# A change to a kernel

A Trainium2 kernel in Tile. Each change is traced through the code before it is run; then its result is given, and at the end why.

## The inputs

From the reference program:

~~~python
kernel_name = 'mk_adj_resnorm_d2_adj_256_4917a7'
_drawn_inputs = setup_inputs
def setup_inputs(seed: int = 0):
    np.random.seed(seed)
    _w = jnp.asarray
    def _rec_inputs():
        import jax
        import jax.numpy as jnp
        _gk = jax.random.key(seed)
        x = -0.0002928 + 1 * jax.random.normal(jax.random.fold_in(_gk, 1), (8, 2048, 256), jnp.float32)
        _a = jax.random.bernoulli(jax.random.fold_in(_gk, 2), 0.00390625, (2048, 2048))
        _a = jnp.logical_or(_a, jnp.swapaxes(_a, -1, -2))
        _a = jnp.logical_or(_a, jnp.eye(2048, dtype=bool))
        adj = _a.astype(jnp.int32)
        return x, adj
    x, adj = _rec_inputs()
    def _L0_gnn_setup():
        import jax, jax.numpy as jnp
        import numpy as np
        ALPHA = 0.2
        NEG_INF = -1000000000000.0
        key = jax.random.key(seed)
        k1, k2, k3, k4, k5 = jax.random.split(key, 5)
        B, N, C_in, C_out = (8, 2048, 256, 256)
        inp = jax.random.normal(k1, (B, N, C_in), dtype=jnp.float32)
        adj = jax.random.randint(k2, (N, N), 0, 2, dtype=jnp.int32)
        limit = 1.414 * np.sqrt(6.0 / (C_in + C_out))
        W1 = jax.random.uniform(k3, (C_in, C_out), jnp.float32, -limit, limit)
        W2 = jax.random.uniform(k4, (C_in, C_out), jnp.float32, -limit, limit)
        W3 = jax.random.uniform(k5, (C_in, C_out), jnp.float32, -limit, limit)
        return {'inp': inp, 'adj': adj, 'W1': W1, 'W2': W2, 'W3': W3}
    _L0_gnn_all = _L0_gnn_setup()
    _L0_gnn_in = {k: v for k, v in _L0_gnn_all.items() if k in ('W1', 'W2', 'W3', )}
    del _L0_gnn_all
    def _L1_gnn_setup():
        import jax, jax.numpy as jnp
        import numpy as np
        IN_DIM = 256
        OUT_DIM = 64
        NUM_HEADS = 4
        ALPHA = 0.2
        NEG_INF = -9000000000000000.0
        key = jax.random.key(seed)
        k1, k2, k3, k4 = jax.random.split(key, 4)
        B, N = (4, 2048)
        h = jax.random.normal(k1, (B, N, IN_DIM), dtype=jnp.float32)
        adj = jax.random.randint(k2, (N, N), 0, 2, dtype=jnp.int32)
        W = jax.random.normal(k3, (IN_DIM, NUM_HEADS * OUT_DIM), dtype=jnp.float32) * (1.0 / np.sqrt(IN_DIM))
        a = jax.random.normal(k4, (2 * OUT_DIM,), dtype=jnp.float32) * (1.0 / np.sqrt(2 * OUT_DIM))
        return {'h': h, 'adj': adj, 'W': W, 'a': a}
    _L1_gnn_all = _L1_gnn_setup()
    _L1_gnn_in = {k: v for k, v in _L1_gnn_all.items() if k in ('W', 'a', )}
    del _L1_gnn_all
    return {
        "x": x,
        "adj": adj,
        "L0_gnn_W1": _L0_gnn_in["W1"],
        "L0_gnn_W2": _L0_gnn_in["W2"],
        "L0_gnn_W3": _L0_gnn_in["W3"],
        "L1_gnn_W": _L1_gnn_in["W"],
        "L1_gnn_a": _L1_gnn_in["a"],
    }
def setup_inputs(seed=0):
    import zlib
    import numpy as np
    out = dict(_drawn_inputs(seed))
    spreads = {}
    factors = {}
    for name, (base, spread) in spreads.items():
        noise = np.random.default_rng([zlib.crc32(name.encode()), seed]).standard_normal(out[name].shape)
        drawn = base * np.exp(spread * noise) if base else spread * noise
        out[name] = jnp.asarray(drawn.astype(out[name].dtype))
    for name, factor in factors.items():
        out[name] = (out[name] * factor).astype(out[name].dtype)
    return out
~~~

## The kernel

This version passes the check below. Parts that the changes do not touch are left out, as marked.

~~~python
from collections import deque
from contextlib import ExitStack
import concourse.bass as bass
import concourse.tile as tile
from concourse import mybir
from concourse.bass import ts
from concourse.masks import make_identity
from concourse._compat import with_exitstack
F32 = mybir.dt.float32
BF16 = mybir.dt.bfloat16
I32 = mybir.dt.int32
I16 = mybir.dt.int16
I8 = mybir.dt.int8
AF = mybir.ActivationFunctionType
ALU = mybir.AluOpType
AX = mybir.AxisListType
PSUM = bass.MemoryType.PSUM
AT = bass.IndirectOffsetOnAxis
P = 128
ALPHA = 0.2
EPS = 1e-5
H = 4
D = 64
MASKED = -127.0
DOWN = 2.0**-60
UP = 2.0**60
LOWEST = -3.0e38
SLOTS = (38, 24, 23, 21, 20, 19, 19, 18, 17, 17, 16, 15, 15, 14, 13, 12)
CHUNK = 2
RING = 16
LEAD = 5
FAR = float(2**16)
class Weights:
    def __init__(self, nc, const, tmp, ps_tile, w1, w2, w3, wq, a, C, tag):
        KC = C // P
        self.ident = const.tile([P, P], F32, tag="ident", name=f"{tag}ident")
        make_identity(nc, self.ident)
        self.mhalf = const.tile([P, 1], F32, tag="mhalf", name=f"{tag}mhalf")
        nc.gpsimd.memset(self.mhalf, -0.5)
        self.w3 = const.tile([P, KC, C], F32, tag="w3", name=f"{tag}w3_sb")
        self.wqs = const.tile([P, KC, C + 2 * H], F32, tag="wqs", name=f"{tag}wqs")
        self.A = const.tile([P, KC, C], F32, tag="A", name=f"{tag}A")
        a_bc = const.tile([P, 2 * D], F32, tag="a_bc", name=f"{tag}a_bc")
        w12 = tmp.tile([P, 2, KC, C], F32, tag="t", name=f"{tag}w12")
# ... lines 45 to 49 left out
        self.of = nc, tmp, ps_tile, C, tag
    def products(self):
        nc, tmp, ps_tile, C, tag = self.of
        w12, a_bc = self.given
        KC = C // P
        wT = tmp.tile([P, 2, KC, C], F32, tag="t", name=f"{tag}wT")
# ... lines 56 to 75 left out
        for k in range(KC):
            for j in range(2):
                prod = tmp.tile([P, H, D], F32, tag="t", name=f"{tag}wa_{k}_{j}")
# ... lines 79 to 87 left out
    def rows_of(self, nc, const, j, C):
        self.wd = const.tile([P, C // P, P], F32, tag="wd", name="wd")
        nc.gpsimd.memset(self.wd, 0.0)
        for k in range(C // P):
            nc.vector.tensor_copy(
                self.wd[:, k, :].rearrange("p (h r) -> p h r", h=H)[:, :, 0],
                self.wqs[:, k, C + (1 - j) * H : C + (2 - j) * H],
            )
# ... lines 96 to 108 left out
):
    nc = tc.nc
    B, N, C = x.shape
    NT = N // P
    KC = C // P
    HB = B // 2
    HC = HB * C
    HG = HB * H
    HW = HC // 2
    CD = C + H
    QW = 2 * CD
    offs = [sum(SLOTS[:t]) for t in range(NT)]
    total = sum(SLOTS)
    const = ctx.enter_context(tc.tile_pool(name="const", bufs=1))
    ring = ctx.enter_context(tc.tile_pool(name="ring", bufs=RING))
    xop = ctx.enter_context(tc.tile_pool(name="xown", bufs=2))
    xrp = ctx.enter_context(tc.tile_pool(name="xres", bufs=3))
    gp = ctx.enter_context(tc.tile_pool(name="g", bufs=2))
    wp = ctx.enter_context(tc.tile_pool(name="wide", bufs=4))
    qp = ctx.enter_context(tc.tile_pool(name="q", bufs=1))
    hsp = ctx.enter_context(tc.tile_pool(name="hs", bufs=2))
    ep = ctx.enter_context(tc.tile_pool(name="e", bufs=3))
    sp = ctx.enter_context(tc.tile_pool(name="small", bufs=4))
    ps = ctx.enter_context(tc.tile_pool(name="ps", bufs=4, space=PSUM))
    psa = ctx.enter_context(tc.tile_pool(name="psa", bufs=4, space=PSUM))
    def ps_tile(name):
        return ps.tile([P, 512], F32, tag="ps", name=name)
    def acc_tile(name):
        return psa.tile([P, 512], F32, tag="acc", name=name)
    def ring_tile(name):
        return ring.tile([P, CHUNK * 2 * QW], F32, tag="ring", name=name)
    def wide_tile(name):
        return wp.tile([P, 2 * QW], F32, tag="t", name=name)
    def gather(dst, table, index):
        nc.gpsimd.indirect_dma_start(
            out=dst, out_offset=None, in_=table, in_offset=AT(ap=index, axis=0),
            bounds_check=table.shape[0] - 1, oob_is_err=False,
        )
    def scatter(group, table, index, src):
        nc.gpsimd.engine_nop()
        ins = nc.gpsimd.indirect_dma_start(
            out=table, out_offset=AT(ap=index, axis=0), in_=src, in_offset=None
        )
        tc.declare_no_dep(ins.ins, group=group, reason="no row is written twice")
        tc.add_to_no_dep_group(group, ins.ins)
# ... lines 154 to 157 left out
    own_d = [tc.dram_tile([N, HG], F32, name=f"own_{h}") for h in range(2)]
# ... lines 159 to 162 left out
    ident = w.ident
# ... lines 164 to 168 left out
    count = xrp.tile([P, N], I16, tag="xr", name="count")
    nc.gpsimd.iota(count, pattern=[[1, N]], base=1, channel_multiplier=0)
    ids = const.tile([P, NT], F32, tag="ids", name="ids")
    nc.gpsimd.iota(
        ids, pattern=[[P, NT]], base=0, channel_multiplier=1, allow_small_or_imprecise_dtypes=True
    )
    meta = hsp.tile([P, NT, 64], I32, tag="hs", name="meta")
    nc.gpsimd.memset(meta, 0)
    cap = const.tile([P, NT], F32, tag="cap", name="cap")
# ... lines 178 to 180 left out
    ones = const.tile([P, P], F32, tag="ones", name="ones")
    nc.gpsimd.memset(ones, 1.0)
    deg = const.tile([P, NT], F32, tag="deg", name="deg")
    junk = hsp.tile([P, N], BF16, tag="hs", name="junk")
    def numbered(v):
        nc.vector.scalar_tensor_tensor(v, v.bitcast(I32), 0.0, count, ALU.is_gt, ALU.mult)
# ... lines 187 to 194 left out
    key = const.tile([P, NT], F32, tag="key", name="key")
    nc.vector.scalar_tensor_tensor(key, deg, float(N), ids, ALU.mult, ALU.subtract)
    nkey = const.tile([P, NT], F32, tag="nkey", name="nkey")
# ... lines 198 to 210 left out
    rank = const.tile([P, NT], F32, tag="rank", name="rank")
    ranki = const.tile([P, NT], I32, tag="ranki", name="ranki")
    sign = const.tile([P, NT // 2], F32, tag="sign", name="sign")
# ... lines 214 to 234 left out
    metas = wp.tile([P, NT, 64], I32, tag="t", name="metas")
    nc.scalar.dma_start(metas, meta_d.rearrange("(t p) n -> p t n", p=P))
    order = const.tile([P, NT], I32, tag="order", name="order")
    nc.vector.tensor_copy(order, metas[:, :, 0])
    degs = const.tile([P, NT], F32, tag="degs", name="degs")
    nc.vector.tensor_copy(degs, metas[:, :, 1])
    orderR = const.tile([P, NT, 2], I32, tag="orderR", name="orderR")
    orderP = const.tile([P, NT, 2], I32, tag="orderP", name="orderP")
    half = const.tile([P, NT, 2], F32, tag="half", name="half")
    oidx = const.tile([P, 2, 2, NT, 2], I32, tag="oidx", name="oidx")
    idx = const.tile([P, total], I32, tag="idx", name="idx")
    idx2 = const.tile([P, 2, SLOTS[0]], I32, tag="idx2", name="idx2")
    neg = const.tile([P, total], F32, tag="neg", name="neg")
# ... lines 248 to 251 left out
    for r in range(2):
        nc.vector.tensor_scalar(half[:, 0, r : r + 1], ids[:, 0:1], 0.0, float(r), ALU.mult, ALU.add)
    meta_r = meta_d.rearrange("(t r p) n -> p t r n", r=2, p=64)
    for c in range(2):
        nc.scalar.dma_start(orderR[64 * c : 64 * c + 64], meta_r[:, :, :, 0])
    for r in range(2):
        nc.vector.tensor_copy(orderR[:, 0, r : r + 1], order[:, 0:1])
    nc.vector.scalar_tensor_tensor(orderP, orderR, 2.0, half, ALU.mult, ALU.add)
    setup.__exit__(None, None, None)
    ctx.enter_context(tc.manual_schedule(engines={mybir.EngineType.Pool}))
    def checks():
        worst = wide_tile("worst")[:, :P]
        nc.gpsimd.memset(worst, 0.0)
        bad = const.tile([P, 2 * NT], F32, tag="bad", name="bad")
# ... lines 266 to 272 left out
        most = const.tile([P, 1], F32, tag="most", name="most")
# ... lines 274 to 283 left out
    def layernorm(y, dst, name):
        st = sp.tile([P, HB, nc.vector.BN_STATS_DIM], F32, tag="st", name=f"st_{name}", bufs=2)
        mv = sp.tile([P, HB, nc.vector.BN_AGGR_DIM], F32, tag="mv", name=f"mv_{name}")
# ... lines 287 to 291 left out
        rstd = sp.tile([P, HB], F32, tag="rstd", name=f"rstd_{name}")
        nc.gpsimd.tensor_scalar_add(rstd, mv[:, :, 1], EPS)
        nc.gpsimd.tensor_tensor(rstd, rstd, w.mhalf.to_broadcast([P, HB]), ALU.pow)
        nmr = sp.tile([P, HB], F32, tag="nmr", name=f"nmr_{name}")
# ... lines 296 to 305 left out
    def transposed(src, name, dst):
        for i in range(2):
            pt = ps_tile(f"ps_t_{name}_{i}")
            for j in range(4):
                nc.tensor.transpose(pt[:, ts(j, P)], src[:, ts(4 * i + j, P)], ident)
            yield
            nc.scalar.copy(dst[:, ts(i, 512)], pt)
        yield
# ... lines 314 to 328 left out
    class Unit:
        def __init__(self, layer, h, t):
            self.layer, self.h, self.t = layer, h, t
            self.K = SLOTS[t]
            self.name = f"{layer}_{h}_{t}"
            wide = self.K <= RING * CHUNK * 3 // 4
            self.parts = [(0, HB, None)] if wide else [(2 * q, 2, q) for q in range(2)]
            self.chunks = [[] for _ in self.parts]
            self.p = [None] * len(self.parts)
            self.ready = False
    scored, tabled = [0], [0]
# ... lines 340 to 344 left out
    def chunk_job(u, i, c):
        b0, nb, q = u.parts[i]
        size = CHUNK * HB // nb
        n = min(size, u.K - c * size)
        r = ring_tile(f"s_{u.name}_{i}_{c}")
        table = (xg, qg)[u.layer][u.h]
        w_ = table.shape[1] * nb // HB
        rows = r[:, : size * w_].rearrange("p (s w) -> p s w", s=size)
        table = table[:, :] if q is None else table.rearrange("n (q c) -> (n q) c", q=2)
        for s in range(n):
            k = c * size + s
            o = offs[u.t] + k
            gather(rows[:, s, :], table, idx[:, o : o + 1] if q is None else idx2[:, q, k : k + 1])
        u.chunks[i].append((rows, n, clock[0]))
    def pump():
        while jobs and credits[0] > 0 and jobs[0][0]():
            credits[0] -= 1
            jobs.popleft()[1]()
    listed = [False] * NT
    loaded = {}
    def list_job(t):
        r = ring_tile(f"nb_{t}")[:, :N]
        if t in up[:3]:
            gather(r.bitcast(I32), adj, order[:, t : t + 1])
        else:
            gather(r, edges[:, :], order[:, t : t + 1])
        loaded[t] = r
    def neighbours(t):
        K, o = SLOTS[t], offs[t]
# ... lines 374 to 379 left out
        m = sp.tile([P, 40], F32, tag="m", name=f"m_{t}")
# ... lines 381 to 388 left out
        far = sp.tile([P, 40], F32, tag="far", name=f"far_{t}", bufs=2)[:, :K]
# ... lines 390 to 393 left out
        if t == 0:
            for q in range(2):
                nc.vector.tensor_scalar(
                    idx2[:, q, :], idx[:, :K], 2.0, float(q), ALU.mult, ALU.add
                )
        listed[t] = True
    def before0(u):
        xo = xop.tile([P, HC], F32, tag="xo", name=f"xo_{u.name}")
        gather(xo, xg[u.h][:, :], order[:, u.t : u.t + 1])
        u.xr = xrp.tile([P, 2, HW], F32, tag="xr", name=f"xr_{u.name}")
        if u.t == 0:
            nc.sync.dma_start(u.xr.rearrange("p r c -> p (r c)"), xo)
        else:
            for r in range(2):
                for c in range(2):
                    nc.sync.dma_start(
                        u.xr[64 * c : 64 * c + 64, r, :], xo[64 * r : 64 * r + 64, ts(c, HW)]
                    )
        for _ in range(4):
            yield
        xT = wide_tile(f"xT_{u.name}")
        yield from transposed(xo, f"x_{u.name}", xT)
        while scored[0] < u.index - 1:
            yield
        u.g = gp.tile([P, HC], F32, tag="g", name=f"g_{u.name}")
        yield from projected(
            xT, w.A, f"g_{u.name}", lambda i, pp: nc.scalar.copy(u.g[:, ts(i, 512)], pp)
        )
        u.ready = True
    def logits0(u):
        while not u.ready:
            yield 0
        for i, (b0, nb, q) in enumerate(u.parts):
            n, K, o = f"{u.name}_{i}", u.K, offs[u.t]
            size = CHUNK * HB // nb
            e = ep.tile([P, nb, K], F32, tag="e", name=f"e_{n}")
            for k in range(K):
                c, s = divmod(k, size)
                while len(u.chunks[i]) <= c:
                    yield 0
                while clock[0] < u.chunks[i][c][2] + 3:
                    yield 0
                rows = u.chunks[i][c][0]
                for b in range(nb):
                    jt = sp.tile([P, C], BF16, tag="j", name=f"j_{n}_{k}_{b}", bufs=1)
                    nc.vector.tensor_tensor_reduce(
                        out=jt,
                        in0=rows[:, s, ts(b, C)],
                        in1=u.g[:, ts(b0 + b, C)],
                        scale=1.0,
                        scalar=0.0,
                        op0=ALU.mult,
                        op1=ALU.add,
                        accum_out=e[:, b, k : k + 1],
                    )
                yield nb / HB
            p = e
            wide = [P, nb, K]
            nc.vector.scalar_tensor_tensor(p, e, ALPHA, e, ALU.mult, ALU.max)
            nc.vector.tensor_tensor(
                p, p, neg[:, o : o + K].unsqueeze(1).to_broadcast(wide), ALU.add
            )
            m = sp.tile([P, nb], F32, tag="m0", name=f"m0_{n}")
            nc.vector.tensor_reduce(m, p, AX.X, ALU.max)
            nc.vector.tensor_tensor(p, p, m.unsqueeze(2).to_broadcast(wide), ALU.subtract)
            nc.scalar.activation(p, p, AF.Exp)
            yield 0
            sm = sp.tile([P, nb], F32, tag="s0", name=f"s0_{n}")
            nc.vector.tensor_reduce(sm, p, AX.X, ALU.add)
            nc.vector.reciprocal(sm, sm)
            nc.vector.tensor_tensor(p, p, sm.unsqueeze(2).to_broadcast(wide), ALU.mult)
            u.p[i] = p
            yield 0
    def add_slot(u, acc, i, k, rows, s):
        b0, nb, q = u.parts[i]
        w_ = (C, CD)[u.layer]
        for c in range(nb // 2):
            for r in range(2):
                rr = slice(64 * r, 64 * r + 64)
                bank, part = (r, c) if q is None else (q, r)
                nc.tensor.matmul(
                    acc[bank][64 * part : 64 * part + 64, :],
                    lhsT=ident[rr, rr],
                    rhs=rows[rr, s, c * 2 * w_ : (c + 1) * 2 * w_].rearrange(
                        "p (j w) -> p j w", j=2
                    )[:, :, :C],
                    start=(k == 0),
                    stop=(k == u.K - 1),
                    tile_position=(64 * r, 64 * part),
                )
    def sums0(u):
        acc = None
        for i, (b0, nb, q) in enumerate(u.parts):
            while u.p[i] is None:
                yield 0
            size = CHUNK * HB // nb
            if acc is None:
                acc = [acc_tile(f"acc_{u.name}_{r}") for r in range(2)]
            for k in range(u.K):
                c, s = divmod(k, size)
                rows, n, _ = u.chunks[i][c]
                for b in range(nb):
                    v = rows[:, s, ts(b, C)]
                    nc.scalar.activation(v, v, AF.Copy, scale=u.p[i][:, b, k : k + 1])
                while evictions:
                    evictions.popleft()()
                add_slot(u, acc, i, k, rows, s)
                if s == n - 1:
                    credits[0] += 1
                yield nb / HB
        def evict():
            u.hs = hsp.tile([P, HC], F32, tag="hs", name=f"hs_{u.name}")
            for r in range(2):
                nc.scalar.copy(u.hs[:, ts(r, HW)], acc[r])
        evictions.append(evict)
    def after0(u):
        h, t, n = u.h, u.t, u.name
        while evictions:
            evictions.popleft()()
        hs = u.hs
        hT = wide_tile(f"hT_{n}")
        yield from transposed(hs, f"h_{n}", hT)
        y = wide_tile(f"y0_{n}")[:, :HC]
        def residual(i, pp):
            nc.vector.scalar_tensor_tensor(
                y[:, ts(i, 512)], pp, 0.0, u.xr[:, i, :], ALU.max, ALU.add
            )
        yield from projected(hT, w.w3, f"h_{n}", residual)
        yb = y.rearrange("p (b c) -> p b c", b=HB)
        yield from layernorm(yb, yb, n)
        nc.sync.dma_start(x1s[h][ts(t, P), :], y)
        x1T = wide_tile(f"x1T_{n}")
        yield from transposed(y, f"x1_{n}", x1T)
        qrow = qp.tile([P, 2, QW], F32, tag="q", name=f"q_{n}")
        so = sp.tile([P, 2, HG // 2], F32, tag="so", name=f"so_{n}", bufs=2)
        for i in range(HB):
            r, j = divmod(i, 2)
            pq = ps_tile(f"ps_q_{n}_{i}")
            for k in range(KC):
                nc.tensor.matmul(
                    pq[:, : C + 2 * H],
                    lhsT=x1T[:, ts(i * KC + k, P)],
                    rhs=w.wqs[:, k, :],
                    start=(k == 0),
                    stop=(k == KC - 1),
                )
            yield
            nc.scalar.copy(qrow[:, r, ts(j, CD)], pq[:, :CD])
            nc.vector.tensor_copy(so[:, r, ts(j, H)], pq[:, CD : CD + H])
        if t == 0:
            nc.sync.dma_start(own_d[h][ts(t, P), :], so.rearrange("p r g -> p (r g)"))
        else:
            for c in range(2):
                nc.sync.dma_start(
                    own_d[h][ts(t, P), ts(c, HG // 2)].rearrange("(r p) g -> p r g", r=2),
                    so[64 * c : 64 * c + 64],
                )
        def store():
            for r in range(2):
                scatter(
                    f"q{h}",
                    qg[h].rearrange("n (q c) -> (n q) c", q=2),
                    orderP[:, t, r : r + 1],
                    qrow[:, r, :],
                )
            tabled[0] += 1
        late.append((clock[0] + 8, store))
    def before1(u):
        h, t = u.h, u.t
        u.own = sp.tile([P, HG], F32, tag="own", name=f"own_{u.name}")
        nc.sync.dma_start(u.own, own_d[h][ts(t, P), :])
        u.ready = True
        yield
    def logits1(u):
        while not u.ready:
            yield 0
        K, o = u.K, offs[u.t]
        for i, (b0, nb, q) in enumerate(u.parts):
            n = f"{u.name}_{i}"
            size = CHUNK * HB // nb
            groups = nb * H
            wide = [P, K, groups]
            so = u.own[:, b0 * H : b0 * H + groups].rearrange("p (b g) -> p b g", b=nb)
            e = ep.tile(wide, F32, tag="e", name=f"e_{n}")
            for c in range(-(-K // size)):
                while len(u.chunks[i]) <= c:
                    yield 0
                while clock[0] < u.chunks[i][c][2] + 5:
                    yield 0
                rows, ns, _ = u.chunks[i][c]
                nc.vector.tensor_tensor(
                    e[:, c * size : c * size + ns, :].rearrange("p s (b g) -> p s b g", b=nb),
                    rows[:, :ns, :].rearrange("p s (b w) -> p s b w", b=nb)[:, :, :, C:],
                    so.unsqueeze(1).to_broadcast([P, ns, nb, H]),
                    ALU.add,
                )
                yield ns * nb / HB
            p = e
            nc.vector.scalar_tensor_tensor(p, e, ALPHA, e, ALU.mult, ALU.max)
            nc.vector.tensor_tensor(
                p, p, neg[:, o : o + K].unsqueeze(2).to_broadcast(wide), ALU.add
            )
            yield 0
            m = sp.tile([P, HG], F32, tag="m1", name=f"m1_{n}")[:, :groups]
            nc.vector.tensor_reduce(m, p.rearrange("p k c -> p c k"), AX.X, ALU.max)
            nc.vector.tensor_tensor(p, p, m.unsqueeze(1).to_broadcast(wide), ALU.subtract)
            nc.scalar.activation(p, p, AF.Exp)
            yield 0
            yield 0
            sm = sp.tile([P, HG], F32, tag="s1", name=f"s1_{n}")[:, :groups]
            nc.vector.tensor_reduce(sm, p.rearrange("p k c -> p c k"), AX.X, ALU.add)
            nc.vector.reciprocal(sm, sm)
            pw = ps_tile(f"p_{n}")[:, : K * groups].rearrange("p (k c) -> p k c", k=K)
            nc.vector.tensor_tensor(pw, p, sm.unsqueeze(1).to_broadcast(wide), ALU.mult)
            u.p[i] = pw
            yield 0
    def sums1(u):
        u.xr = xrp.tile([P, 2, HW], F32, tag="xr", name=f"xr_{u.name}")
        nc.sync.dma_start(u.xr.rearrange("p r c -> p (r c)"), x1s[u.h][ts(u.t, P), :])
        acc = None
        while evictions:
            evictions.popleft()()
        for i, (b0, nb, q) in enumerate(u.parts):
            while u.p[i] is None:
                yield 0
            size = CHUNK * HB // nb
            if acc is None:
                acc = [acc_tile(f"acc_{u.name}_{r}") for r in range(2)]
            for c in range(-(-u.K // size)):
                rows, n, _ = u.chunks[i][c]
                k0 = c * size
                v = rows[:, :n, :].rearrange("p s (b w) -> p (s b) w", b=nb)
                v = v[:, :, :C].rearrange("p a (g d) -> p a g d", d=D)
                pv = u.p[i][:, k0 : k0 + n, :].rearrange("p k (b g) -> p (k b) g", b=nb)
                nc.vector.tensor_tensor(
                    v, v, pv.unsqueeze(3).to_broadcast([P, n * nb, H, D]), ALU.mult
                )
                for s in range(n):
                    add_slot(u, acc, i, k0 + s, rows, s)
                    if s == n - 1:
                        credits[0] += 1
                    yield nb / HB
        u.acc = acc
    def after1(u):
        h, t, n = u.h, u.t, u.name
        ex = wide_tile(f"ex_{n}")[:, :HC]
        for r in range(2):
            nc.scalar.activation(ex[:, ts(r, HW)], u.acc[r], AF.Exp)
        nc.scalar.activation(ex, ex, AF.Relu, bias=ones[:, 0:1], scale=-1.0)
        yield
        yield
        y = u.xr.rearrange("p r c -> p (r c)")
        nc.vector.tensor_tensor(y, y, ex, ALU.subtract)
        yield
        for r in range(2):
            nc.vector.scalar_tensor_tensor(
                u.xr[:, r, :], u.acc[r], 0.0, u.xr[:, r, :], ALU.max, ALU.add
            )
        yield
        o = wide_tile(f"o_{n}")[:, :HC].rearrange("p (b c) -> p b c", b=HB)
        yield from layernorm(y.rearrange("p (b c) -> p b c", b=HB), o, n)
        for r in range(2):
            for j in range(2):
                scatter(
                    "out",
                    out.rearrange("b n c -> (b n) c"),
                    oidx[:, h, j, t, r : r + 1],
                    o[:, 2 * r + j, :],
                )
            yield
# ... lines 664 to 666 left out
    for j, u in enumerate(units):
# ... lines 668 to 673 left out
        for i, (b0, nb, q) in enumerate(u.parts):
            size = CHUNK * HB // nb
            for c in range(-(-u.K // size)):
# ... lines 677 to 684 left out
    before = (before0, before1)
    logits = (logits0, logits1)
    sums = (sums0, sums1)
    after = (after0, after1)
    ahead = [0.0]
    def all_logits():
        for u in units:
            yield from logits[u.layer](u)
            scored[0] += 1
    def finish(u):
        yield from after[u.layer](u)
# ... lines 696 to 698 left out
    def tick(limit):
        pump()
        while late and late[0][0] <= clock[0]:
            late.popleft()[1]()
        for _ in range(2):
            if ahead[0] < limit:
                ahead[0] += next(stream, 0)
        for queue in queues:
            for _ in range(min(len(queue), 2)):
                if queue and next(queue[0], queue) is queue:
                    queue.popleft()
        clock[0] += 1
# ... lines 711 to 749 left out
):
    nc = tc.nc
    B, N, C = x.shape
    NT = N // P
    KC = C // P
    NCH = N // 512
    const = ctx.enter_context(tc.tile_pool(name="gconst", bufs=1))
    maskp = ctx.enter_context(tc.tile_pool(name="gmask", bufs=1))
    xp = ctx.enter_context(tc.tile_pool(name="gxrow", bufs=NT))
    widep = ctx.enter_context(tc.tile_pool(name="gwide", bufs=2 * H))
    valp = ctx.enter_context(tc.tile_pool(name="gval", bufs=1))
    tp = ctx.enter_context(tc.tile_pool(name="gt", bufs=4))
    ptp = ctx.enter_context(tc.tile_pool(name="gpT", bufs=2))
    ep = ctx.enter_context(tc.tile_pool(name="gepi", bufs=2))
    sp = ctx.enter_context(tc.tile_pool(name="gsmall", bufs=8))
    ps = ctx.enter_context(tc.tile_pool(name="gps", bufs=3, space=PSUM))
    psa = ctx.enter_context(tc.tile_pool(name="gpsa", bufs=2, space=PSUM))
    def ps_tile(name):
        return ps.tile([P, 1024], F32, tag="ps", name=name)
    def wide_tile(name):
        return widep.tile([P, N], F32, tag="wide", name=name)
# ... lines 771 to 773 left out
    ident = w.ident
    mask = maskp.tile([P, NT, N], I8, tag="mask", name="gmask")
    for it in range(NT):
        t = tp.tile([P, N], I32, tag="t", name=f"gadj_{it}")
        nc.scalar.dma_start(t, adj[ts(it, P), :])
        nc.vector.tensor_scalar(mask[:, it, :], t, 0.0, MASKED, ALU.is_le, ALU.mult)
    def batch(b):
        xrows = []
        for it in range(NT):
            t = xp.tile([P, C], F32, tag="x", name=f"gx_{it}")
            nc.sync.dma_start(t, x[b, ts(it, P), :])
            xrows.append(t)
        def transpose_rows(dst, name):
            for g in range(NT // 4):
                pt = ps_tile(f"gps_x_{name}_{g}").rearrange("p (k n) -> p k n", k=KC)
                for j in range(4):
                    for k in range(KC):
                        nc.tensor.transpose(
                            pt[:, k, ts(j, P)], xrows[4 * g + j][:, ts(k, P)], ident
                        )
                nc.vector.tensor_copy(dst[0][:, ts(g, 512)], pt[:, 0, :])
                nc.scalar.copy(dst[1][:, ts(g, 512)], pt[:, 1, :])
        def transpose_p(t, name):
            pT = ptp.tile([P, NT, P], F32, tag="pT", name=f"gpT_{name}")
            for half in range(2):
                pt = ps_tile(f"gps_t_{name}_{half}").rearrange("p (j n) -> p j n", n=P)
                for j in range(8):
                    nc.tensor.transpose(pt[:, j, :], t[:, ts(half * 8 + j, P)], ident)
                nc.scalar.copy(pT[:, ts(half, 8), :], pt)
            return pT
        def masked_max(t, it, name):
            mx = sp.tile([P, 1], F32, tag="mx", name=f"gmx_{name}")
# ... lines 806 to 815 left out
            nm = sp.tile([P, 1], F32, tag="nm", name=f"gnm_{name}")
            nc.vector.tensor_scalar_mul(nm, mx, -1.0)
            return nm
        def layernorm(y, dst, name):
            st = sp.tile([P, nc.vector.BN_STATS_DIM], F32, tag="st", name=f"gst_{name}")
            nc.vector.bn_stats(st, y)
            mv = sp.tile([P, nc.vector.BN_AGGR_DIM], F32, tag="mv", name=f"gmv_{name}")
            nc.vector.bn_aggr(mv, st)
            rstd = sp.tile([P, 1], F32, tag="rstd", name=f"grstd_{name}")
            nc.gpsimd.tensor_scalar_add(rstd, mv[:, 1:2], EPS)
            nc.gpsimd.tensor_tensor(rstd, rstd, w.mhalf, ALU.pow)
            nc.vector.tensor_scalar(dst, y, mv[:, 0:1], rstd, ALU.subtract, ALU.mult)
# ... lines 828 to 843 left out
        h3 = valp.tile([P, NT, C], F32, tag="val", name="gh3")
# ... lines 845 to 856 left out
        for it in range(NT):
            t = tp.tile([P, N], F32, tag="t", name=f"gt0_{it}")
# ... lines 859 to 872 left out
            sm = sp.tile([P, 1], F32, tag="sm0", name=f"gsm0_{it}")
            nc.scalar.activation(t, t, AF.Exp, bias=nm, accum_out=sm)
            pT = transpose_p(t, f"0_{it}")
            acc = psa.tile([P, 512], F32, tag="acc", name=f"gacc0_{it}")[:, :C]
# ... lines 877 to 880 left out
            rs = sp.tile([P, 1], F32, tag="rs0", name=f"grs0_{it}")
            nc.vector.reciprocal(rs, sm)
            u = ep.tile([P, C], F32, tag="u", name=f"gu0_{it}")
            nc.scalar.activation(u, acc, AF.Relu, scale=rs)
            y = ep.tile([P, C], F32, tag="y", name=f"gy0_{it}")
# ... lines 886 to 889 left out
        dT = tp.tile([P, N], F32, tag="t", name="gdT")
# ... lines 891 to 902 left out
        q = valp.tile([P, NT, C], F32, tag="val", name="gq")
        s = sp.tile([P, NT, H], F32, tag="s", name="gs", bufs=1)
# ... lines 905 to 925 left out
        for it in range(NT):
            sm = sp.tile([P, H], F32, tag="sm1", name=f"gsm1_{it}")
            acc = psa.tile([P, 512], F32, tag="acc", name=f"gacc1_{it}")[:, :C]
            for h in range(H):
                t = tp.tile([P, N], F32, tag="t", name=f"gt1_{it}_{h}")
# ... lines 931 to 944 left out
            rs = sp.tile([P, H], F32, tag="rs1", name=f"grs1_{it}")
            nc.vector.reciprocal(rs, sm)
            u = ep.tile([P, C], F32, tag="u", name=f"gu1_{it}")
# ... lines 948 to 953 left out
            n = ep.tile([P, C], F32, tag="n", name=f"gn_{it}")
            nc.vector.tensor_scalar_min(n, u, 0.0)
            nc.scalar.activation(n, n, AF.Exp)
            y = ep.tile([P, C], F32, tag="y", name=f"gy1_{it}")
# ... lines 958 to 975 left out
):
    nc = tc.nc
    flagp = ctx.enter_context(tc.tile_pool(name="flag", bufs=1))
    flag = flagp.tile([1, 1], I32, tag="flag", name="flag")
# ... lines 980 to 985 left out
_INS = ["x", "adj", "L0_gnn_W1", "L0_gnn_W2", "L0_gnn_W3", "L1_gnn_W", "L1_gnn_a"]
def kernel(**inputs):
# ... lines 988 to 994 left out
    for name in _INS:
        v = _np.ascontiguousarray(inputs[name])
        arrays[f"in_{name}_dram"] = v
        args.append(
            nc.dram_tensor(
# ... lines 1000 to 1002 left out
    shape = tuple(inputs["x"].shape)
    args.append(nc.dram_tensor("out_0_dram", shape, F32, kind="ExternalOutput").ap())
# ... lines 1005 to 1009 left out
~~~

## The check

Each version is built for the chip and then run in the instruction-level simulator with its race detector on. The run must end, and the outputs must be finite and agree with the reference within bounds. A version can fail by a data race, a semaphore race, a deadlock, NaN or inf, wrong values, a read of memory that it has not written, or a refusal by the build. The simulator fills memory that was never written with NaN and refuses most reads of bytes that still belong to an earlier tile. Tile gives a tile its slot at its first write; tiles of one tag take their slots in the order in which the code first writes them, while other ready work may be reordered; a deadlock over slots is found when the kernel is built.

## Change 1, to the kernel above

~~~diff
--- before.py
+++ after.py
@@ -243,19 +243,14 @@
     half = const.tile([P, NT, 2], F32, tag="half", name="half")
     oidx = const.tile([P, 2, 2, NT, 2], I32, tag="oidx", name="oidx")
     idx = const.tile([P, total], I32, tag="idx", name="idx")
-    idx2 = const.tile([P, 2, SLOTS[0]], I32, tag="idx2", name="idx2")
     neg = const.tile([P, total], F32, tag="neg", name="neg")
     nc.vector.tensor_scalar(
         half.rearrange("p t r -> p (t r)"),
         ids[:, 0:1].to_broadcast([P, 2 * NT]), 63.5, None, ALU.is_gt,
     )
-    for r in range(2):
-        nc.vector.tensor_scalar(half[:, 0, r : r + 1], ids[:, 0:1], 0.0, float(r), ALU.mult, ALU.add)
     meta_r = meta_d.rearrange("(t r p) n -> p t r n", r=2, p=64)
     for c in range(2):
         nc.scalar.dma_start(orderR[64 * c : 64 * c + 64], meta_r[:, :, :, 0])
-    for r in range(2):
-        nc.vector.tensor_copy(orderR[:, 0, r : r + 1], order[:, 0:1])
     nc.vector.scalar_tensor_tensor(orderP, orderR, 2.0, half, ALU.mult, ALU.add)
     setup.__exit__(None, None, None)
     ctx.enter_context(tc.manual_schedule(engines={mybir.EngineType.Pool}))
@@ -331,10 +326,11 @@
             self.layer, self.h, self.t = layer, h, t
             self.K = SLOTS[t]
             self.name = f"{layer}_{h}_{t}"
-            wide = self.K <= RING * CHUNK * 3 // 4
-            self.parts = [(0, HB, None)] if wide else [(2 * q, 2, q) for q in range(2)]
+            n = self.K if self.K <= RING * CHUNK * 3 // 4 else -(-self.K // 2)
+            self.parts = [(k, min(n, self.K - k)) for k in range(0, self.K, n)]
             self.chunks = [[] for _ in self.parts]
             self.p = [None] * len(self.parts)
+            self.m, self.s = [], []
             self.ready = False
     scored, tabled = [0], [0]
     evictions = deque()
@@ -343,18 +339,14 @@
     credits = [RING]
     jobs = deque()
     def chunk_job(u, i, c):
-        b0, nb, q = u.parts[i]
-        size = CHUNK * HB // nb
-        n = min(size, u.K - c * size)
+        k0, K = u.parts[i]
+        n = min(CHUNK, K - c * CHUNK)
         r = ring_tile(f"s_{u.name}_{i}_{c}")
         table = (xg, qg)[u.layer][u.h]
-        w_ = table.shape[1] * nb // HB
-        rows = r[:, : size * w_].rearrange("p (s w) -> p s w", s=size)
-        table = table[:, :] if q is None else table.rearrange("n (q c) -> (n q) c", q=2)
+        rows = r[:, : CHUNK * table.shape[1]].rearrange("p (s w) -> p s w", s=CHUNK)
         for s in range(n):
-            k = c * size + s
-            o = offs[u.t] + k
-            gather(rows[:, s, :], table, idx[:, o : o + 1] if q is None else idx2[:, q, k : k + 1])
+            o = offs[u.t] + k0 + c * CHUNK + s
+            gather(rows[:, s, :], table[:, :], idx[:, o : o + 1])
         u.chunks[i].append((rows, n, clock[0]))
     def pump():
         while jobs and credits[0] > 0 and jobs[0][0]():
@@ -391,24 +383,16 @@
         nc.vector.scalar_tensor_tensor(
             idx[:, o : o + K], m[:, :K], 1.0, far, ALU.subtract, ALU.add
         )
-        if t == 0:
-            for q in range(2):
-                nc.vector.tensor_scalar(
-                    idx2[:, q, :], idx[:, :K], 2.0, float(q), ALU.mult, ALU.add
-                )
         listed[t] = True
     def before0(u):
         xo = xop.tile([P, HC], F32, tag="xo", name=f"xo_{u.name}")
         gather(xo, xg[u.h][:, :], order[:, u.t : u.t + 1])
         u.xr = xrp.tile([P, 2, HW], F32, tag="xr", name=f"xr_{u.name}")
-        if u.t == 0:
-            nc.sync.dma_start(u.xr.rearrange("p r c -> p (r c)"), xo)
-        else:
-            for r in range(2):
-                for c in range(2):
-                    nc.sync.dma_start(
-                        u.xr[64 * c : 64 * c + 64, r, :], xo[64 * r : 64 * r + 64, ts(c, HW)]
-                    )
+        for r in range(2):
+            for c in range(2):
+                nc.sync.dma_start(
+                    u.xr[64 * c : 64 * c + 64, r, :], xo[64 * r : 64 * r + 64, ts(c, HW)]
+                )
         for _ in range(4):
             yield
         xT = wide_tile(f"xT_{u.name}")
@@ -423,88 +407,127 @@
     def logits0(u):
         while not u.ready:
             yield 0
-        for i, (b0, nb, q) in enumerate(u.parts):
-            n, K, o = f"{u.name}_{i}", u.K, offs[u.t]
-            size = CHUNK * HB // nb
-            e = ep.tile([P, nb, K], F32, tag="e", name=f"e_{n}")
+        for i, (k0, K) in enumerate(u.parts):
+            n, o = f"{u.name}_{i}", offs[u.t] + k0
+            e = ep.tile([P, HB, K], F32, tag="e", name=f"e_{n}")
             for k in range(K):
-                c, s = divmod(k, size)
+                c, s = divmod(k, CHUNK)
                 while len(u.chunks[i]) <= c:
                     yield 0
                 while clock[0] < u.chunks[i][c][2] + 3:
                     yield 0
                 rows = u.chunks[i][c][0]
-                for b in range(nb):
+                for b in range(HB):
                     jt = sp.tile([P, C], BF16, tag="j", name=f"j_{n}_{k}_{b}", bufs=1)
                     nc.vector.tensor_tensor_reduce(
                         out=jt,
                         in0=rows[:, s, ts(b, C)],
-                        in1=u.g[:, ts(b0 + b, C)],
+                        in1=u.g[:, ts(b, C)],
                         scale=1.0,
                         scalar=0.0,
                         op0=ALU.mult,
                         op1=ALU.add,
                         accum_out=e[:, b, k : k + 1],
                     )
-                yield nb / HB
+                yield 1
             p = e
-            wide = [P, nb, K]
+            wide = [P, HB, K]
             nc.vector.scalar_tensor_tensor(p, e, ALPHA, e, ALU.mult, ALU.max)
             nc.vector.tensor_tensor(
                 p, p, neg[:, o : o + K].unsqueeze(1).to_broadcast(wide), ALU.add
             )
-            m = sp.tile([P, nb], F32, tag="m0", name=f"m0_{n}")
+            m = sp.tile([P, HG], F32, tag="m1", name=f"m_{n}")[:, :HB]
             nc.vector.tensor_reduce(m, p, AX.X, ALU.max)
             nc.vector.tensor_tensor(p, p, m.unsqueeze(2).to_broadcast(wide), ALU.subtract)
             nc.scalar.activation(p, p, AF.Exp)
             yield 0
-            sm = sp.tile([P, nb], F32, tag="s0", name=f"s0_{n}")
+            sm = sp.tile([P, HG], F32, tag="s1", name=f"s_{n}")[:, :HB]
             nc.vector.tensor_reduce(sm, p, AX.X, ALU.add)
-            nc.vector.reciprocal(sm, sm)
-            nc.vector.tensor_tensor(p, p, sm.unsqueeze(2).to_broadcast(wide), ALU.mult)
+            if len(u.parts) == 1:
+                nc.vector.reciprocal(sm, sm)
+                nc.vector.tensor_tensor(p, p, sm.unsqueeze(2).to_broadcast(wide), ALU.mult)
+            u.m.append(m)
+            u.s.append(sm)
             u.p[i] = p
             yield 0
-    def add_slot(u, acc, i, k, rows, s):
-        b0, nb, q = u.parts[i]
-        w_ = (C, CD)[u.layer]
-        for c in range(nb // 2):
+    def shares(u, G):
+        f = sp.tile([P, 2, HG], F32, tag="f", name=f"f_{u.name}", bufs=1)[:, :, :G]
+        top = sp.tile([P, HG], F32, tag="top", name=f"top_{u.name}", bufs=1)[:, :G]
+        nc.vector.tensor_tensor(top, u.m[0], u.m[1], ALU.max)
+        for i in range(2):
+            nc.vector.tensor_tensor(f[:, i, :], u.m[i], top, ALU.subtract)
+        nc.scalar.activation(f, f, AF.Exp)
+        for i in range(2):
+            nc.vector.tensor_tensor(u.s[i], u.s[i], f[:, i, :], ALU.mult)
+        nc.vector.tensor_tensor(top, u.s[0], u.s[1], ALU.add)
+        nc.vector.reciprocal(top, top)
+        nc.vector.tensor_tensor(f, f, top.unsqueeze(1).to_broadcast([P, 2, G]), ALU.mult)
+        pf = ps_tile(f"ps_f_{u.name}")[:, : 2 * G].rearrange("p (i r g) -> p i r g", i=2, r=2)
+        for c in range(2):
             for r in range(2):
                 rr = slice(64 * r, 64 * r + 64)
-                bank, part = (r, c) if q is None else (q, r)
                 nc.tensor.matmul(
-                    acc[bank][64 * part : 64 * part + 64, :],
+                    pf[64 * c : 64 * c + 64, :, r, :],
+                    lhsT=ident[rr, rr],
+                    rhs=f[rr, :, ts(c, G // 2)],
+                    start=True,
+                    stop=True,
+                    tile_position=(64 * r, 64 * c),
+                )
+        fs = sp.tile([P, 2, 2, HG // 2], F32, tag="fs", name=f"fs_{u.name}", bufs=1)
+        fs = fs[:, :, :, : G // 2]
+        nc.vector.tensor_copy(fs, pf)
+        return fs
+    def add_slot(u, acc, k, K, rows, s):
+        w_ = (C, CD)[u.layer]
+        for c in range(2):
+            for r in range(2):
+                rr = slice(64 * r, 64 * r + 64)
+                nc.tensor.matmul(
+                    acc[r][64 * c : 64 * c + 64, :],
                     lhsT=ident[rr, rr],
                     rhs=rows[rr, s, c * 2 * w_ : (c + 1) * 2 * w_].rearrange(
                         "p (j w) -> p j w", j=2
                     )[:, :, :C],
                     start=(k == 0),
-                    stop=(k == u.K - 1),
-                    tile_position=(64 * r, 64 * part),
+                    stop=(k == K - 1),
+                    tile_position=(64 * r, 64 * c),
                 )
     def sums0(u):
-        acc = None
-        for i, (b0, nb, q) in enumerate(u.parts):
+        accs = []
+        for i, (k0, K) in enumerate(u.parts):
             while u.p[i] is None:
                 yield 0
-            size = CHUNK * HB // nb
-            if acc is None:
-                acc = [acc_tile(f"acc_{u.name}_{r}") for r in range(2)]
-            for k in range(u.K):
-                c, s = divmod(k, size)
+            acc = [acc_tile(f"acc_{u.name}_{i}_{r}") for r in range(2)]
+            for k in range(K):
+                c, s = divmod(k, CHUNK)
                 rows, n, _ = u.chunks[i][c]
-                for b in range(nb):
+                for b in range(HB):
                     v = rows[:, s, ts(b, C)]
                     nc.scalar.activation(v, v, AF.Copy, scale=u.p[i][:, b, k : k + 1])
                 while evictions:
                     evictions.popleft()()
-                add_slot(u, acc, i, k, rows, s)
+                add_slot(u, acc, k, K, rows, s)
                 if s == n - 1:
                     credits[0] += 1
-                yield nb / HB
+                yield 1
+            accs.append(acc)
         def evict():
             u.hs = hsp.tile([P, HC], F32, tag="hs", name=f"hs_{u.name}")
+            if len(accs) == 1:
+                for r in range(2):
+                    nc.scalar.copy(u.hs[:, ts(r, HW)], accs[0][r])
+                return
+            fs = shares(u, HB)
             for r in range(2):
-                nc.scalar.copy(u.hs[:, ts(r, HW)], acc[r])
+                for j in range(2):
+                    v = u.hs[:, ts(2 * r + j, C)]
+                    nc.scalar.activation(
+                        v, accs[0][r][:, ts(j, C)], AF.Copy, scale=fs[:, 0, r, j : j + 1]
+                    )
+                    nc.vector.scalar_tensor_tensor(
+                        v, accs[1][r][:, ts(j, C)], fs[:, 1, r, j : j + 1], v, ALU.mult, ALU.add
+                    )
         evictions.append(evict)
     def after0(u):
         h, t, n = u.h, u.t, u.name
@@ -540,14 +563,11 @@
             yield
             nc.scalar.copy(qrow[:, r, ts(j, CD)], pq[:, :CD])
             nc.vector.tensor_copy(so[:, r, ts(j, H)], pq[:, CD : CD + H])
-        if t == 0:
-            nc.sync.dma_start(own_d[h][ts(t, P), :], so.rearrange("p r g -> p (r g)"))
-        else:
-            for c in range(2):
-                nc.sync.dma_start(
-                    own_d[h][ts(t, P), ts(c, HG // 2)].rearrange("(r p) g -> p r g", r=2),
-                    so[64 * c : 64 * c + 64],
-                )
+        for c in range(2):
+            nc.sync.dma_start(
+                own_d[h][ts(t, P), ts(c, HG // 2)].rearrange("(r p) g -> p r g", r=2),
+                so[64 * c : 64 * c + 64],
+            )
         def store():
             for r in range(2):
                 scatter(
@@ -567,78 +587,94 @@
     def logits1(u):
         while not u.ready:
             yield 0
-        K, o = u.K, offs[u.t]
-        for i, (b0, nb, q) in enumerate(u.parts):
-            n = f"{u.name}_{i}"
-            size = CHUNK * HB // nb
-            groups = nb * H
-            wide = [P, K, groups]
-            so = u.own[:, b0 * H : b0 * H + groups].rearrange("p (b g) -> p b g", b=nb)
+        for i, (k0, K) in enumerate(u.parts):
+            n, o = f"{u.name}_{i}", offs[u.t] + k0
+            wide = [P, K, HG]
+            so = u.own.rearrange("p (b g) -> p b g", b=HB)
             e = ep.tile(wide, F32, tag="e", name=f"e_{n}")
-            for c in range(-(-K // size)):
+            for c in range(-(-K // CHUNK)):
                 while len(u.chunks[i]) <= c:
                     yield 0
                 while clock[0] < u.chunks[i][c][2] + 5:
                     yield 0
                 rows, ns, _ = u.chunks[i][c]
                 nc.vector.tensor_tensor(
-                    e[:, c * size : c * size + ns, :].rearrange("p s (b g) -> p s b g", b=nb),
-                    rows[:, :ns, :].rearrange("p s (b w) -> p s b w", b=nb)[:, :, :, C:],
-                    so.unsqueeze(1).to_broadcast([P, ns, nb, H]),
+                    e[:, c * CHUNK : c * CHUNK + ns, :].rearrange("p s (b g) -> p s b g", b=HB),
+                    rows[:, :ns, :].rearrange("p s (b w) -> p s b w", b=HB)[:, :, :, C:],
+                    so.unsqueeze(1).to_broadcast([P, ns, HB, H]),
                     ALU.add,
                 )
-                yield ns * nb / HB
+                yield ns
             p = e
             nc.vector.scalar_tensor_tensor(p, e, ALPHA, e, ALU.mult, ALU.max)
             nc.vector.tensor_tensor(
                 p, p, neg[:, o : o + K].unsqueeze(2).to_broadcast(wide), ALU.add
             )
             yield 0
-            m = sp.tile([P, HG], F32, tag="m1", name=f"m1_{n}")[:, :groups]
+            m = sp.tile([P, HG], F32, tag="m1", name=f"m1_{n}")
             nc.vector.tensor_reduce(m, p.rearrange("p k c -> p c k"), AX.X, ALU.max)
             nc.vector.tensor_tensor(p, p, m.unsqueeze(1).to_broadcast(wide), ALU.subtract)
             nc.scalar.activation(p, p, AF.Exp)
             yield 0
             yield 0
-            sm = sp.tile([P, HG], F32, tag="s1", name=f"s1_{n}")[:, :groups]
+            pw = ps_tile(f"p_{n}")[:, : K * HG].rearrange("p (k c) -> p k c", k=K)
+            sm = sp.tile([P, HG], F32, tag="s1", name=f"s1_{n}")
             nc.vector.tensor_reduce(sm, p.rearrange("p k c -> p c k"), AX.X, ALU.add)
-            nc.vector.reciprocal(sm, sm)
-            pw = ps_tile(f"p_{n}")[:, : K * groups].rearrange("p (k c) -> p k c", k=K)
-            nc.vector.tensor_tensor(pw, p, sm.unsqueeze(1).to_broadcast(wide), ALU.mult)
+            if len(u.parts) == 1:
+                nc.vector.reciprocal(sm, sm)
+                nc.vector.tensor_tensor(pw, p, sm.unsqueeze(1).to_broadcast(wide), ALU.mult)
+            else:
+                nc.vector.tensor_copy(pw, p)
+            u.m.append(m)
+            u.s.append(sm)
             u.p[i] = pw
             yield 0
     def sums1(u):
         u.xr = xrp.tile([P, 2, HW], F32, tag="xr", name=f"xr_{u.name}")
         nc.sync.dma_start(u.xr.rearrange("p r c -> p (r c)"), x1s[u.h][ts(u.t, P), :])
-        acc = None
         while evictions:
             evictions.popleft()()
-        for i, (b0, nb, q) in enumerate(u.parts):
+        u.accs = []
+        for i, (k0, K) in enumerate(u.parts):
             while u.p[i] is None:
                 yield 0
-            size = CHUNK * HB // nb
-            if acc is None:
-                acc = [acc_tile(f"acc_{u.name}_{r}") for r in range(2)]
-            for c in range(-(-u.K // size)):
+            acc = [acc_tile(f"acc_{u.name}_{i}_{r}") for r in range(2)]
+            for c in range(-(-K // CHUNK)):
                 rows, n, _ = u.chunks[i][c]
-                k0 = c * size
-                v = rows[:, :n, :].rearrange("p s (b w) -> p (s b) w", b=nb)
+                v = rows[:, :n, :].rearrange("p s (b w) -> p (s b) w", b=HB)
                 v = v[:, :, :C].rearrange("p a (g d) -> p a g d", d=D)
-                pv = u.p[i][:, k0 : k0 + n, :].rearrange("p k (b g) -> p (k b) g", b=nb)
+                pv = u.p[i][:, c * CHUNK : c * CHUNK + n, :]
+                pv = pv.rearrange("p k (b g) -> p (k b) g", b=HB)
                 nc.vector.tensor_tensor(
-                    v, v, pv.unsqueeze(3).to_broadcast([P, n * nb, H, D]), ALU.mult
+                    v, v, pv.unsqueeze(3).to_broadcast([P, n * HB, H, D]), ALU.mult
                 )
                 for s in range(n):
-                    add_slot(u, acc, i, k0 + s, rows, s)
+                    add_slot(u, acc, c * CHUNK + s, K, rows, s)
                     if s == n - 1:
                         credits[0] += 1
-                    yield nb / HB
-        u.acc = acc
+                    yield 1
+            u.accs.append(acc)
     def after1(u):
         h, t, n = u.h, u.t, u.name
+        v = u.accs[0]
+        if len(u.accs) == 2:
+            fs = shares(u, HG)
+            v = wide_tile(f"v_{n}")[:, :HC]
+            v = [v[:, ts(r, HW)] for r in range(2)]
+            v2 = wide_tile(f"v2_{n}")[:, :HC]
+            for r in range(2):
+                for i, d in ((0, v[r]), (1, v2[:, ts(r, HW)])):
+                    nc.vector.tensor_tensor(
+                        d.rearrange("p (a d) -> p a d", d=D),
+                        u.accs[i][r].rearrange("p (a d) -> p a d", d=D),
+                        fs[:, i, r, :].unsqueeze(2).to_broadcast([P, HG // 2, D]),
+                        ALU.mult,
+                    )
+                nc.vector.tensor_tensor(v[r], v[r], v2[:, ts(r, HW)], ALU.add)
+            yield
         ex = wide_tile(f"ex_{n}")[:, :HC]
         for r in range(2):
-            nc.scalar.activation(ex[:, ts(r, HW)], u.acc[r], AF.Exp)
+            nc.scalar.activation(ex[:, ts(r, HW)], v[r], AF.Exp)
         nc.scalar.activation(ex, ex, AF.Relu, bias=ones[:, 0:1], scale=-1.0)
         yield
         yield
@@ -647,7 +683,7 @@
         yield
         for r in range(2):
             nc.vector.scalar_tensor_tensor(
-                u.xr[:, r, :], u.acc[r], 0.0, u.xr[:, r, :], ALU.max, ALU.add
+                u.xr[:, r, :], v[r], 0.0, u.xr[:, r, :], ALU.max, ALU.add
             )
         yield
         o = wide_tile(f"o_{n}")[:, :HC].rearrange("p (b c) -> p b c", b=HB)
@@ -671,9 +707,8 @@
         elif j + 2 < NT:
             t = up[j + 2]
             jobs.append((lambda: True, lambda t=t: list_job(t)))
-        for i, (b0, nb, q) in enumerate(u.parts):
-            size = CHUNK * HB // nb
-            for c in range(-(-u.K // size)):
+        for i, (k0, K) in enumerate(u.parts):
+            for c in range(-(-K // CHUNK)):
                 jobs.append(
                     (
                         lambda u=u: listed[u.t] and (u.layer == 0 or tabled[0] >= NT * (u.h + 1)),
~~~

### Trace

1. The hunks, in order.
- Setup: drops `idx2` and the two `t = 0` overrides of `half` and `orderR`.
- `Unit`: a wide unit is split by slots `(k0, K)` instead of by batch pair; adds `u.m`, `u.s`.
- `chunk_job`: full-width rows, `CHUNK` slots per `ring` tile, index column `offs[u.t] + k0 + c*CHUNK + s`.
- `neighbours`, `before0`: drop the `idx2` writes and the `u.t == 0` load of `xr`.
- `logits0`: `e` is `[P, HB, K]`; tags `m0`, `s0` become `m1`, `s1`; normalisation only with one part.
- New `shares`: tags `f`, `top`, `fs` (bufs=1), one `ps` tile `pf`, four row- and column-tiled matmuls.
- `add_slot`, `sums0`: two `acc` tiles per part; `evict` combines the parts.
- `after0`: drops the `t == 0` store of `own_d`.
- `logits1`, `sums1`, `after1`: the same split; `pw` in `ps`; new wide tiles `v`, `v2`.
- Job list: chunk counts per part.

2. Constants. B=8, HB=4, C=256, HC=1024, HG=16, HW=512, CD=260, QW=520. The threshold is 16*2*3//4 = 24. Only t=0 (K=38) exceeds it: n=19, parts `(0,19)`, `(19,19)`. K=24 gives one part `(0,24)`. Four units have two parts: both layers, both h. Lines that fix the unit order and drive the loop are left out.

3. Chunks and indices. Per part ceil(19/2)=10 chunks; the last has n = 19-18 = 1. Part 0 reads `idx` columns 0..18, part 1 columns 19..37, which is inside `offs[1]` = 38. `neg[:, o : o + K]` uses the same `o`. A ring tile has 2*2*520 = 2080 floats; rows take 2*1024 = 2048 (layer 0) or 2*1040 = 2080 (layer 1), the widths the one-part units use with `size = CHUNK`. Both fit.

4. Can the ring starve? The unit has 20 chunks for 16 credits. Part 0 needs 10 chunks before `u.p[0]` is set. `sums` of part 0 then does `credits[0] += 1` at each `s == n - 1`, ten times, the last at k=18 (c=9, s=0, n=1). Part 1 gets 6 chunks early and the other 4 from returned credits. No step needs more than 10 tiles of one part at once.

5. Layout after dropping the `t == 0` cases. `add_slot` now writes `acc[r][64c:64c+64]` from rows `rr` and batch pair c. Partition 64c+p of bank r holds node 64r+p, pair c. `before0` puts `xo[64r.., ts(c, HW)]` into `xr[64c.., r, :]`, the same map. `orderR[64c+p, t, r]` holds node t*128+r*64+p from the two DMAs, which cover every t, so t=0 is written. `half` is `ids > 63.5`, that is c, so `orderP = 2*node + c` names the right half row of `qg`. The `own_d` store maps `so[64c+p, r]` to row r*64+p, columns `ts(c, 8)`. The lines that fill `oidx` are not printed.

6. Banks in `add_slot`. Row tile 0 writes `acc[0]` and row tile 64 writes `acc[1]`, two live tiles and so two banks. c selects quadrants 0-1 or 2-3, so each group's `start=(k == 0)` clears only its own quadrants. A two-part unit holds 4 `acc` tiles, all of `psa` (bufs=4). For k=0 of part 0, `while evictions` runs before `add_slot`, so the previous unit's copies are traced before the first write of the new accumulators. The following unit's first `add_slot` is likewise preceded by this unit's `evict`. For layer 1, the next unit's accumulators wait for `after1`; whether that can cycle depends on the omitted driver.

7. The matmuls of `shares`, G=4 in layer 0. The slice is `[:, : 2 * G]`, 8 floats per partition. The rearrange `p (i r g) -> p i r g` with i=2, r=2 gives g = 8/4 = 2 = G//2. `rhs=f[rr, :, ts(c, G // 2)]` is `[64, 2, 2]` and the output `pf[64c.., :, r, :]` is `[64, 2, 2]`; the shapes agree, and `fs[:, :, :, :2]` matches `pf`. With G=16 the slice has 32 floats and g=8. All of `pf` lies in one `ps_tile`, `[P, 512]` fp32, one 2 KiB bank.

8. The four trips:
- c=0, r=0: tile (0,0), partitions 0-63, columns 0,1,4,5.
- c=0, r=1: tile (64,0), partitions 0-63, columns 2,3,6,7.
- c=1, r=0: tile (0,64), partitions 64-127, columns 0,1,4,5.
- c=1, r=1: tile (64,64), partitions 64-127, columns 2,3,6,7.

Does the second `start=True` destroy the first result? The Trainium skill, page "PSUM — Partial Sum Buffer", states that `first_mm` clears the written-bits and not the data, and nothing accumulates here. The data survives, and all 8 columns on all 128 partitions are written before `tensor_copy(fs, pf)`.

9. Do trips 1 and 2 collide? They are neighbours on TensorE, use different row tiles (0 and 64), and write the same bank in the same quadrants 0-1. Trips 3 and 4 do the same in quadrants 2-3. The same page states that different row tiles may not access one bank at the same time, that software has to synchronise them, and that such writes raise a collision or give wrong sums even though the columns differ. The Trainium skill, page "TensorE: Matmul & The Clock Gate", states that matmuls on distinct row groups run concurrently, starting about 4 ns apart. In-order start and end therefore do not separate them. Tile gives two TensorE instructions queue order only, so no data dependency adds a wait. Both read `f` and `ident`, which are ready before trip 1. No printed line stands between the matmuls. `add_slot` avoids this by making r select the bank; `shares` makes r select columns. The conflict exists on every schedule, first in `evict` of the first layer-0 unit with t=0.

10. Arithmetic of the merge. f_i = exp(m_i - top), s_i is scaled by f_i, and f_i is divided by the total; this is the usual two-part softmax. Can a wholly masked part give NaN? If a node in tile 0 had at most 19 neighbours, it would have none in slots 19..37. Then p is e plus `neg`, its own max is subtracted, and exp stays finite if `neg` is finite and the rows hold written bytes. f_1 is then near 0. The values of `neg` come from omitted lines of `neighbours`. The gather skips out-of-bounds rows, so the ring bytes read there depend on omitted lines too.

11. Remaining operands. In `evict`, ScalarE writes `v` from `accs[0][r]`, then VectorE reads `accs[1][r]` as its one PSUM input, with the scalar from SBUF. In `after1` each multiply has one PSUM input, and half r of `v` and of `v2` is fully written before the add of that r. `pw` takes 19*16 = 304 floats of 512. `m1` and `s1` have 4 slots; the two parts hold 2 until `shares`, while later units' logits ask for more. `ps` holds two `pw` plus `pf`. `wp` holds `v`, `v2`, `ex`, `o`, and in the order of the code `v2` is last read before `ex` is first written. A slot cycle among these is possible but cannot be formed from the printed lines.

12. Weighing. The row-tile conflict in `pf` is certain on every schedule. A slot deadlock would be met earlier, at build, but it is only possible. Layout, indices and arithmetic close on printed lines. The forecast is a PSUM bank conflict between the matmuls at `tile_position=(0, 0)` and `(64, 0)` in `shares`, reported as a data race.

Verdict before the run: it fails with a data race (chance of passing: 10 in 100).

### Result

The version failed with a data race.

~~~text
PsumBankConflict: PSUM bank conflict (core 0): PE WRITE(ps_f_0_0_0_9127) and the earlier PE WRITE(ps_f_0_0_0_9127) both use PSUM bank 2, partitions 0-31, and nothing orders them: the earlier instruction is PE instruction #2006 and engine PE is only synchronized with PE instructions through #1945. PSUM collision: two Tensor Engine matmuls from different row tiles (stationary operands at SBUF partitions 0 and 64, tiling mode 64x64) write the same PSUM bank quadrant (partitions 0-63 and 0-63) without ordering. The PE array runs different row tiles of one tiling mode concurrently; on trn2 this is NRT error 1004 (PSUM_COLLISION) at 4 or more fp32 columns per matmul and silently wrong sums at 1-2 columns.
Prior Instruction I-9128 :  PE Matmult wait:S[DVE_49]>=1807 out=[dt.float32@ps_f_0_0_0_9127_set:[[512, 64], [4, 2], [1, 2]]] in=[dt.float32@f_0_0_0_9116_set:[[32, 64], [16, 2], [1, 2]], dt.float32@ident_109_set:[[128, 64], [1, 64]]] start_tensor_calc=True stop_tensor_calc=True tile_size=(64, 64) tile_position=(0, 0) 
Current Instruction I-9129 :  PE Matmult out=[dt.float32@ps_f_0_0_0_9127_set+2:[[512, 64], [4, 2], [1, 2]]] in=[dt.float32@f_0_0_0_9116_set+2048:[[32, 64], [16, 2], [1, 2]], dt.float32@ident_109_set+8256:[[128, 64], [1, 64]]] start_tensor_calc=True stop_tensor_calc=True tile_size=(64, 64) tile_position=(64, 0) 
Current Instruction Traceback:
  File 
~~~

## Trying a fix

Step 9 found it: I-9128 at `tile_position=(0, 0)` and I-9129 at `(64, 0)` both write `ps_f_0_0_0_9127`, bank 2. One row tile for all four matmuls removes the pair. Two `pf` tiles would also do, at the price of another `ps` slot.

~~~diff
--- before.py
+++ after.py
@@ -466,12 +466,11 @@
         for c in range(2):
             for r in range(2):
-                rr = slice(64 * r, 64 * r + 64)
                 nc.tensor.matmul(
                     pf[64 * c : 64 * c + 64, :, r, :],
-                    lhsT=ident[rr, rr],
-                    rhs=f[rr, :, ts(c, G // 2)],
+                    lhsT=ident[:, ts(r, 64)],
+                    rhs=f[:, :, ts(c, G // 2)],
                     start=True,
                     stop=True,
-                    tile_position=(64 * r, 64 * c),
+                    tile_position=(0, 64 * c),
                 )
         fs = sp.tile([P, 2, 2, HG // 2], F32, tag="fs", name=f"fs_{u.name}", bufs=1)
~~~

Each matmul now spans all 128 rows; `ident[:, ts(r, 64)]` picks rows 64r to 64r+63 and multiplies the rest of the finite `f` by zero, so `pf` keeps its values and no second row tile exists. Tile counts stay the same, and the build had already passed. The 128 by 64 tile shape is new among the printed lines. Unrun merge code and layer 1, with `oidx` and `neg` in omitted lines, remain the larger risk. Chance of passing: 82 in 100.

The patched version passed the check.

The pass confirms that the four matmuls of `shares` no longer conflict and that the merge agrees with the reference in the simulator for these inputs; the patched version was not run on a chip. The patch cures the fault: one row tile is left, so queue order is enough. The other place to mend is the `ps_tile` call: one tile for each `r`, as `acc[r]` gives in `add_slot`.

## Why change 1 failed

The rule, from the Trainium skill, page "PSUM — Partial Sum Buffer": different row tiles of one tiling mode of TensorE may not write one bank in the same 32-partition quadrant at the same time, disjoint columns do not help, and software must order them. `add_slot` after the change, and before it in the one-part units, uses the same four tile positions, protected by `acc[r]`, which gives each row tile its own bank. Before the change the two-part units had `bank, part = (q, r)`: both row tiles wrote the bank of `acc[q]`, but in different quadrants, and that version passed. A chip would be harmed too: error 1004 at 4 or more columns, and each matmul of `shares` writes 4 or 16.

The trace in hindsight. The forecast of the trace was right. Step 9 decided it, on the bank named in step 7 and the row tiles and partitions listed in step 8. Steps 5, 6, 10 and 11 left points open on left-out lines: `oidx`, the driver, `neg`, slot cycles. The first run reached the simulator, so the build had found no slot deadlock. The patched version differs from the failing one in the matmuls of `shares` alone and passed, so the layout, the masked slots and the merge arithmetic hold in the simulator for these inputs. No second fault showed.

To carry over. When a change adds matmuls with `tile_position`, list the row tile, the tiling mode, the PSUM bank and the output quadrants of each: two different row tiles of one tiling mode that write the same quadrant of one bank with nothing to order them collide even on disjoint columns. Let the row index select the PSUM tile or the quadrants, let all the matmuls into that quadrant use one row tile, or order them by a wait.
